# A change to a kernel

A Trainium2 kernel in raw Bass. Each change is traced through the code before it is run; then its result is given, and at the end why.

## The inputs

From the reference program:

~~~python
kernel_name = 'mk_metaformer_d1_conv_nhwc256_r2_6b6798'
~~~

The reference program's inputs, by name, type and shape:

~~~text
x: float32 [32, 32, 32, 128]
L0_conv_w_qkv: float32 [128, 384]
L0_conv_b_qkv: float32 [384]
L0_conv_w_o: float32 [128, 128]
L0_conv_b_o: float32 [128]
L0_ffn_W_gat: float32 [128, 16]
L0_ffn_att_src: float32 [4, 4]
L0_ffn_att_dst: float32 [4, 4]
L0_ffn_b_gat: float32 [16]
L0_ffn_ln_gamma: float32 [16]
L0_ffn_ln_beta: float32 [16]
L0_ffn_W1: float32 [4, 128, 256]
L0_ffn_b1: float32 [4, 256]
L0_ffn_W2: float32 [4, 256, 128]
L0_ffn_b2: float32 [4, 128]
L0_ffn_edge_index: int32 [2, 524288]
~~~

## The kernel

This version passes the check below. Parts that the changes do not touch are left out, as marked.

~~~python
from contextlib import ExitStack
import concourse.bass as bass
from concourse import mybir
F32 = mybir.dt.float32
I32 = mybir.dt.int32
BF16 = mybir.dt.bfloat16
ALU = mybir.AluOpType
ACT = mybir.ActivationFunctionType
AX_X = mybir.AxisListType.X
P = 128
BANK = 512
NODES = 32768
# ... lines 13 to 28 left out
LOOPS_AT = P - 32
# ... lines 30 to 128 left out
def place_sort(spare, steps):
# ... lines 130 to 133 left out
    for step in walk.walk():
# ... lines 135 to 154 left out
        for _ in range(n):
# ... lines 156 to 164 left out
IMAGES = 32
# ... lines 166 to 170 left out
WGRID = SIDE // WIN
SHIFT = 4
PAD = SIDE + SHIFT
HEADS = 8
HDIM = P // HEADS
PAIRS = WGRID * WGRID // 2
GROUPS = HEADS // 2
VW = 2 * (HDIM + 1)
# ... lines 179 to 183 left out
KM_DONE = 16 * HEADS
SETUP = 14
OUT_SLOTS = 2
NEG = -1.0e9
SCALE = HDIM ** -0.5
EPS_LN = 1e-6
EPS_TOKEN = 1e-5
def attention(nc, x, w_qkv, b_qkv, w_o, b_o, w_gat, att_src, att_dst, edge_index, x2_out, tnT_out, node_rows, sorted_keys):
    with ExitStack() as ctx:
        def sb(name, shape, dt=F32):
            return ctx.enter_context(nc.sbuf_tensor("attn_" + name, shape, dt))
        def ps(name, shape=(P, BANK)):
            return ctx.enter_context(nc.psum_tensor("attn_" + name, list(shape), F32))
        def sem(name):
            return ctx.enter_context(nc.semaphore("attn_" + name))
# ... lines 199 to 202 left out
        wo = sb("wo", [P, P])
        wo_turned = sb("wo_turned", [P, P])
        wfold = sb("wfold", [P, 3 * P])
        bfold = sb("bfold", [P, 4])
        wgat = sb("wgat", [P, NROW])
        wprod = sb("wprod", [P, 2, GDIM])
        bias = sb("bias", [P, 4])
        attv = sb("attv", [P, 2, GDIM])
        ident = sb("ident", [P, P])
        zero = sb("zero", [1, 1])
        minus_half = sb("minus_half", [P, TILES])
        mi = sb("mi", [P, 4, WTOK], I32)
        parity = sb("parity", [P, 1], I32)
        bases = sb("bases", [P, 2])
        masks = sb("masks", [P, 3, WTOK], BF16)
        ones = sb("ones", [P, P], BF16)
        xin = sb("xin", [P, TILES, P])
        normed = sb("normed", [P, TILES, P])
        xres = sb("xres", [P, TILES, P])
        x2 = sb("x2", [P, TILES, P])
        tnT = sb("tnT", [P, TOKENS])
        hrow = sb("hrow", [P, TILES, NROW])
        wmaj = sb("wmaj", [P, WGRID, WGRID, WTOK])
        ywin = [sb(f"ywin{i}", [P, WGRID, WGRID, WTOK]) for i in range(2)]
        obias = sb("obias", [P, P])
        orest = sb("orest", [P, P])
        oparts = [sb(f"oparts{i}", [P, P], BF16) for i in range(3)]
        osplit = sb("osplit", [P, TILES // 2, P], BF16)
        all_ones = sb("all_ones", [P, P], BF16)
        qT = [[sb(f"qT{s}{h}", [P, BANK]) for h in range(2)] for s in range(2)]
        kT = [[sb(f"kT{s}{h}", [P, BANK]) for h in range(2)] for s in range(2)]
        km = [sb(f"km{s}", [P, 2, HEADS // 2, HWIN, WTOK]) for s in range(2)]
        vx = [sb(f"vx{s}", [P, 2 * PAIRS, GROUPS, VW]) for s in range(2)]
        S = [sb(f"S{i}", [P, 2, 2, HEADS // 2, WTOK]) for i in range(RING_S)]
# ... lines 237 to 242 stand in the diff
        nw = [sb(f"nw{i}", [P, 8, TILES]) for i in range(2)]
        score_bank = ps("score", [P, 2, BANK])
        turn_bank = ps("turn", [P, 2, BANK])
        out_bank = ps("out", [P, OUT_SLOTS, BANK])
        misc = [ps("misc0"), ps("misc1")]
        s_w = sem("s_w")
        s_c = sem("s_c")
        s_cv = sem("s_cv")
        s_full = [sem("s_full0"), sem("s_full1")]
        s_free = [sem("s_free0"), sem("s_free1")]
        s_xin = sem("s_xin")
        s_xres = sem("s_xres")
        s_xn = sem("s_xn")
        s_tn = sem("s_tn")
        s_km = [[sem(f"s_km{s}{r}") for r in range(2)] for s in "ab"]
        s_kz = sem("s_kz")
        s_stat = [sem("s_statf"), sem("s_statc")]
        s_sc = sem("s_sc")
        s_mx = sem("s_mx")
        s_sub = sem("s_sub")
        s_exp = sem("s_exp")
        s_pt = sem("s_pt")
# ... lines 265 to 270 stand in the diff
        s_tst = sem("s_tst")
        s_hst = sem("s_hst")
        s_moment = [sem("s_momentf"), sem("s_momentc")]
        s_dev = sem("s_dev")
        s_dst = sem("s_dst")
        s_src = sem("s_src")
        s_keys = sem("s_keys")
        s_loops = sem("s_loops")
        s_sort = sem("s_sort")
        s_upper = sem("s_upper")
        s_store = sem("s_store")
        SLOT_TASKS = [["Av0", "Bv0"],
                      ["Ak1", "Bk1", "Aq1"],
                      ["Bq1", "Av1", "Bv1"],
                      ["FT0", "FT1", "Ao1", "Bo1"],
# ... lines 286 to 292 stand in the diff
        FIRST_STEP, LAST_STEP = -2, IMAGES + 5
        SLOT_US = 7.8
        def spare(slot):
            k, j = divmod(slot, PAIRS)
            n = k + FIRST_STEP
            if n < 0:
                return 3.0 if n == -1 and j > 0 else 0.0
            two = LAG["B"] <= n < IMAGES
            busy = (2.5 if two else 1.5) + 0.8
            busy += (0.7, 0.7, 0.7, 0.7, 3.6, -0.6, -0.9, 1.7)[j]
            return SLOT_US - (0.0 if two else 1.5) - busy
        def mask_of(j, e):
            below, right = j // 2 == WGRID - 1, j % 2 == 1 and e == 1
            return {(False, False): None, (False, True): 0, (True, False): 1, (True, True): 2}[(below, right)]
        turns, turn_tasks, transfers, sort_operations = place_sort(spare, PAIRS)
        def active(what, n):
            return 0 <= n - LAG[what] < IMAGES
        def tasks_of(n, j):
            return [t for t in SLOT_TASKS[j] if active(t, n)] + turn_tasks.get((n - FIRST_STEP) * PAIRS + j, [])
        place = {}
        for n in range(FIRST_STEP, LAST_STEP):
            for j in range(PAIRS):
                for t in tasks_of(n, j):
                    i = len(place)
                    place[t if t[0] == "S" else (t, n - LAG[t])] = (i % 2, i // 2 + 1)
        def where(n, task):
            return place[task if task[0] == "S" else (task, n - LAG[task])]
        def wait_full(eng, task, m):
            b, k = place[task, m]
            eng.wait_ge(s_full[b], k)
        def wait_free(eng, task, m):
            b, k = place[task, m]
            eng.wait_ge(s_free[b], k)
        def later(n, j, slots):
            return (n, j - slots) if j >= slots else (n - 1, j - slots + PAIRS)
        def streams(n):
            return [s for s in "AB" if active(s, n)]
        def span(n):
            on = streams(n)
            return STREAM[on[0]], STREAM[on[-1]] + 1
# ... lines 333 to 338 left out
        def _(sp):
# ... lines 340 to 350 left out
            sp.dma_start(obias[:, :], b_o.rearrange("(o d) -> o d", o=1).to_broadcast([P, P])).then_inc(s_w, 16)
            sp.dma_start(attv[:, 0, :], att_src.rearrange("(o h) e -> o (h e)", o=1).to_broadcast([P, GDIM])).then_inc(s_w, 16)
            sp.dma_start(attv[:, 1, :], att_dst.rearrange("(o h) e -> o (h e)", o=1).to_broadcast([P, GDIM])).then_inc(s_w, 16)
            sp.dma_start(keys[0][:, :].bitcast(I32), edge_index[1, :].rearrange("(p c) -> p c", p=P)).then_inc(s_dst, 16)
            sp.dma_start(keys[1][:, :].bitcast(I32), edge_index[0, :].rearrange("(p c) -> p c", p=P)).then_inc(s_src, 16)
            def own_rows(s, m, h):
                st = STREAM[s]
                wait_free(sp, f"{s}k{h}", m)
                if m > 0:
                    sp.wait_ge(s_sc, (m - 1 + LAG[s]) * PAIRS + 4 * h + 4)
                for head in range(HEADS):
                    lo = head * HDIM
                    sp.dma_start(km[st][lo:lo + HDIM, h, head % (HEADS // 2), :, :].rearrange("p w k -> p (w k)"),
                                 kT[st][h][lo:lo + HDIM, :]).then_inc(s_km[st][h], 16)
# ... lines 365 to 378 left out
            for n in steps:
                for transfer in transfers.pop(n - FIRST_STEP, ()):
                    sorted_part(*transfer)
                for s in streams(n):
                    own_rows(s, n - LAG[s], 1)
                if 0 < n + 2 < IMAGES:
                    load_x(n + 2)
                if active("CZ0", n):
                    m = n - LAG["CZ0"]
                    if m > 0:
                        wait_full(sp, "CZ0", m - 1)
                        wait_full(sp, "CZ1", m - 1)
                    sp.dma_start(xres[:, :, :], x[m].rearrange("(j r) c d -> (r c) j d", j=TILES)).then_inc(s_xres, 16)
                if active("Ak0", n):
                    own_rows("A", n - LAG["Ak0"], 0)
                if active("CH0", n):
                    m = n - LAG["CH0"]
                    wait_free(sp, "CH0", m)
                    sp.dma_start(node_rows[m].rearrange("(j p) d -> p j d", p=P), hrow[:, :, :]).then_inc(s_hst, 16)
                if active("Bk0", n):
                    own_rows("B", n - LAG["Bk0"], 0)
                if active("CZ0", n):
                    m = n - LAG["CZ0"]
                    wait_free(sp, "CZ0", m)
                    wait_free(sp, "CZ1", m)
                    sp.dma_start(x2_out[m].rearrange("(j p) d -> p j d", p=P), x2[:, :, :]).then_inc(s_x2st, 16)
                if active("CT0", n):
                    m = n - LAG["CT0"]
                    wait_free(sp, "CT0", m)
                    wait_free(sp, "CT1", m)
# ... lines 409 to 413 left out
            sp.wait_ge(s_x2st, 16 * IMAGES)
            sp.wait_ge(s_tst, 16 * IMAGES)
            sp.wait_ge(s_hst, 16 * IMAGES)
        @block.gpsimd
        def _(pool):
# ... lines 419 to 429 left out
            for s in range(2):
                pool.memset(vx[s][:, :, :, :].rearrange("p w g c -> p (w g c)"), 0.0).then_inc(s_c, 1)
            pool.wait_ge(s_c, 8)
            for s in range(2):
                pool.memset(vx[s][0:WTOK, :, :, HDIM:HDIM + 1], 1.0).then_inc(s_c, 1)
                pool.memset(vx[s][WTOK:P, :, :, VW - 1:VW], 1.0).then_inc(s_c, 1)
            pool.wait_ge(s_c, 12)
            pool.memset(zero[:, :], 0.0).then_inc(s_kz, 1)
            pool.memset(minus_half[:, :], -0.5).then_inc(s_c, 1)
            for s in range(2):
                pool.memset(km[s][:, :, :, :, :].rearrange("p r h w k -> p (r h w k)"), 0.0).then_inc(s_kz, 1)
            pool.wait_ge(s_c, 13)
            deviations = [0]
            def link(ins):
                ins.then_inc(s_dev, 1)
                deviations[0] += 1
                pool.wait_ge(s_dev, deviations[0])
            def deviation(k, m):
                v, half, y, h, shift, gap, square, total = (nw[k][:, i, :] for i in range(8))
                eps = (EPS_LN, EPS_TOKEN)[k]
                (mean0, sum0), (mean1, sum1) = ((st6[k][:, :, 3 * i + 1], st6[k][:, :, 3 * i + 2]) for i in range(2))
                pool.wait_ge(s_moment[k], m + 1)
                pool.tensor_tensor(shift, mean0, mean1, ALU.add)
                pool.tensor_tensor(total, sum0, sum1, ALU.add)
                link(pool.tensor_tensor(gap, mean0, mean1, ALU.subtract))
                pool.tensor_scalar(total, total, 1.0 / P, eps, ALU.mult, ALU.add)
                link(pool.tensor_tensor(square, gap, gap, ALU.mult))
                link(pool.tensor_scalar(square, square, 0.25, None, ALU.mult))
                link(pool.tensor_tensor(v, total, square, ALU.add))
                pool.tensor_scalar(half, v, -0.5, None, ALU.mult)
                link(pool.tensor_scalar(shift, shift, -0.5, None, ALU.mult))
                link(pool.tensor_tensor(y, v, minus_half[:, :], ALU.pow))
                link(pool.tensor_tensor(h, y, y, ALU.mult))
                link(pool.tensor_tensor(h, h, half, ALU.mult))
# ... lines 464 to 474 stand in the diff
            act.wait_ge(s_c, 13)
            act.wait_ge(s_fold, 1)
            act.activation(wo_turned[:, :], turn_bank[:, 0, 0:P], ACT.Copy).then_inc(s_fold, 1)
            act.activation(bfold[:, 3:4], turn_bank[:, 0, P:P + 1], ACT.Identity, bias=bias[:, 3:4]).then_inc(s_fold, 1)
            act.wait_ge(s_fold, 4)
            act.activation(wfold[:, :], turn_bank[:, 1, 0:3 * P], ACT.Copy).then_inc(s_fold, 1)
            for c in range(3):
                act.activation(bfold[:, c:c + 1], turn_bank[:, 1, 3 * P + c:3 * P + c + 1], ACT.Identity,
                               bias=bias[:, c:c + 1]).then_inc(s_fold, 1)
            act.wait_ge(s_fold, 8)
            def take(n, task):
                b, k = where(n, task)
                act.wait_ge(s_full[b], k)
                return misc[b], s_free[b]
            def queries_or_keys(n, task):
                st, h, m = STREAM[task[0]], int(task[2]), n - LAG[task]
                t, free = take(n, task)
                if m > 0:
                    if task[1] == "q":
                        act.wait_ge(s_sc, (m - 1 + LAG[task[0]]) * PAIRS + 4 * h + 4)
                    else:
                        act.wait_ge(s_km[st][h], KM_DONE * m)
                dst, col = ((qT, 0), (kT, 1))[task[1] == "k"]
                act.activation(dst[st][h][:, :], t[:, :], ACT.Identity, bias=(bias, bfold)[st][:, col:col + 1]).then_inc(free, 1)
            def values(n, task):
                st, h, m = STREAM[task[0]], int(task[2]), n - LAG[task]
                t, free = take(n, task)
                if m > 0:
                    act.wait_ge(s_pv, (n - 1) * PAIRS + 4 * h + 4)
                w = slice(PAIRS * h, PAIRS * h + PAIRS)
                src = t[:, :].rearrange("p (w g d) -> p w g d", w=PAIRS, g=GROUPS)
                act.activation(vx[st][0:WTOK, w, :, 0:HDIM], src[0:WTOK], ACT.Copy)
                act.activation(vx[st][WTOK:P, w, :, HDIM + 1:VW - 1], src[WTOK:P], ACT.Copy).then_inc(free, 1)
            def attended(n, task):
                m, h = n - LAG[task], int(task[2])
# ... lines 510 to 512 left out
                if task[0] == "B" and m > 0:
                    wait_full(act, "CZ0", m - 1)
                    wait_full(act, "CZ1", m - 1)
                for a in range(2):
# ... lines 517 to 525 left out
                    for lower in range(2):
                        rows, to = (slice(0, SHIFT), slice(SHIFT, WIN)) if lower == 0 else (slice(SHIFT, WIN), slice(0, SHIFT))
                        window = ywin[m % 2][:, (2 * h + a - 1 + lower) % WGRID, :, :].rearrange("p b (h c) -> p b h c", h=WIN)[:, :, to, :]
                        part = t[:, a * 256:(a + 1) * 256].rearrange("p (b h c) -> p b h c", b=WGRID, h=WIN)[:, :, rows, :]
                        act.activation(window[:, :, :, 0:SHIFT], part[:, :, :, SHIFT:WIN], ACT.Copy)
                        act.activation(window[:, 0:WGRID - 1, :, SHIFT:WIN], part[:, 1:WGRID, :, 0:SHIFT], ACT.Copy)
                        last = act.activation(window[:, WGRID - 1, :, SHIFT:WIN], part[:, 0, :, 0:SHIFT], ACT.Copy)
                last.then_inc(free, 1)
            def result(n, task):
                m, i = n - LAG[task], int(task[2])
# ... lines 536 to 540 left out
                act.activation(x2[:, 4 * i:4 * i + 4, :].rearrange("p j d -> p (j d)"), t[:, :], ACT.Copy).then_inc(free, 1)
            def tokens(n, task):
                m, i = n - LAG[task], int(task[2])
# ... lines 544 to 547 left out
                act.activation(tnT[:, i * BANK:(i + 1) * BANK], t[:, :], ACT.Copy).then_inc(free, 1)
            def features(n, task):
                m = n - LAG[task]
# ... lines 551 to 553 left out
                act.activation(hrow[:, :, :], t[:, 0:TILES * NROW].rearrange("p (j e) -> p j e", e=NROW), ACT.Copy
                               ).then_inc(free, 1)
            def image(n, task):
                i = int(task[2])
                t, free = take(n, task)
                for a in range(2):
                    src = t[:, a * 256:(a + 1) * 256].rearrange("p (h b c) -> p h b c", h=WIN, b=WGRID)
                    out = wmaj[:, 2 * i + a, :, :].rearrange("p b (h c) -> p h b c", h=WIN)
                    last = act.activation(out, src, ACT.Copy)
                last.then_inc(free, 1)
            def turned(n, task):
                index, q = map(int, task[1:].split("."))
                turn = turns[index]
                t, free = take(n, task)
                if turn.part == U:
                    out = upper[1 - turn.at]
                else:
                    first = turn.part * HALF + q * BANK
                    out = keys[1 - turn.at][:, first:first + BANK]
                for (src, factor), (dst, _) in zip(signs(turn.kind, t[:, 0:turn.width]), signs(turn.kind, out)):
                    last = act.activation(dst, src, ACT.Copy, scale=factor)
                last.then_inc(free, 1)
            def normalise(k, src, tiles):
                for j in tiles:
                    last = act.activation(normed[:, j, :], src[:, j, :], ACT.Identity, bias=nw[k][:, 4, j:j + 1],
                                          scale=nw[k][:, 2, j:j + 1])
                return last
            def head_normalised(n, tiles):
                m = n + 1
                act.wait_ge(s_stat[0], m + 1)
                if 0 <= n - 1 - LAG["CT0"] < IMAGES:
                    for t in ("CT0", "CT1"):
                        wait_full(act, t, n - 1 - LAG[t])
                normalise(0, xin, tiles).then_inc(s_xn, 1)
            def tail_normalised(n, tiles):
                m = n - LAG["CT0"]
                act.wait_ge(s_stat[1], m + 1)
                if active("FT0", n):
                    for t in ("FT0", "FT1"):
                        wait_full(act, t, n - LAG[t])
                elif m > 0:
                    for t in ("CT0", "CT1"):
                        wait_full(act, t, m - 1)
                normalise(1, x2, tiles).then_inc(s_tn, 1)
# ... lines 598 to 603 stand in the diff
                    if streams(k):
                        act.wait_ge(s_sub, k * PAIRS + i + 1)
                        lo, hi = span(k)
                        t = S[i % RING_S][:, :, lo:hi, :, :].rearrange("p a s h k -> p a (s h k)")
                        act.activation(t, t, ACT.Exp, scale=SCALE).then_inc(s_exp, 1)
                    k, i = later(n, j, 2)
                    if streams(k):
                        act.wait_ge(s_pt, k * PAIRS + i + 1)
                        if k > 0 or i >= 2:
                            act.wait_ge(s_pv, k * PAIRS + i - 1)
# ... lines 614 to 619 stand in the diff
                        head_normalised(n, range(TILES // 2, TILES))
                    if j == 5 and active("CT0", n):
                        tail_normalised(n, range(TILES // 2, TILES))
                    for task in tasks_of(n, j):
                        if task[0] == "S":
                            turned(n, task)
                        elif task[:2] in KINDS:
                            KINDS[task[:2]](n, task)
                    if j == 3 and active("CT0", n):
                        tail_normalised(n, range(0, TILES // 2))
        @block.tensor
        def _(pe):
            pe.wait_ge(s_w, 16 * 8)
            pe.wait_ge(s_c, 13)
            pe.transpose(turn_bank[:, 0, 0:P], wo[:, :], ident[:, :])
            pe.matmul(turn_bank[:, 0, P:P + 1], wo[:, :], bias[:, 2:3], start=True, stop=True).then_inc(s_fold, 1)
            pe.wait_ge(s_fold, 3)
            pe.matmul(turn_bank[:, 1, 0:3 * P], wo_turned[:, :], wqkv[:, :], start=True, stop=True)
            for c in range(3):
                last = pe.matmul(turn_bank[:, 1, 3 * P + c:3 * P + c + 1], wqkv[:, c * P:(c + 1) * P], bfold[:, 3:4],
                                 start=True, stop=True)
            last.then_inc(s_fold, 1)
            pe.wait_ge(s_fold, 8)
            def take(n, task):
                b, k = where(n, task)
                if k > 1:
                    pe.wait_ge(s_free[b], k - 1)
                return misc[b]
            def wait_source(s, m):
                for i in range(2):
                    wait_free(pe, f"FT{i}" if s == "A" else f"Ao{i}", m)
            def source(s, m):
                return wmaj if s == "A" else ywin[m % 2]
            def queries_or_keys(n, task):
                s, h, m = task[0], int(task[2]), n - LAG[task]
# ... lines 655 to 659 left out
            def values(n, task):
                s, h, m = task[0], int(task[2]), n - LAG[task]
# ... lines 662 to 664 left out
                wv = w[:, 2 * P:3 * P].rearrange("p (g e d) -> p e g d", g=GROUPS, e=2)
                for i in range(PAIRS):
                    a, b = divmod(PAIRS * h + i, WGRID)
# ... lines 668 to 670 left out
            def attended(n, task):
                st, h = STREAM[task[0]], int(task[2])
                t = take(n, task)
                k = n - LAG[task] + LAG[task[0]]
                pe.wait_ge(s_nrm, (k * PAIRS + 4 * h + 4) // OUT_SLOTS)
                for i in range(PAIRS // 2):
                    last = pe.transpose(t[:, i * P:(i + 1) * P], att[h][:, i, st, :], ident[:, :])
                return last
            def result(n, task):
                m, i = n - LAG[task], int(task[2])
# ... lines 681 to 691 left out
            def tiles(n, task):
                i, m = int(task[2]), n - LAG[task]
# ... lines 694 to 698 left out
            def graph_features(n, task):
                m = n - LAG[task]
# ... lines 701 to 716 left out
                return last
            KINDS = {"Aq": queries_or_keys, "Ak": queries_or_keys, "Bq": queries_or_keys, "Bk": queries_or_keys,
                     "Av": values, "Bv": values, "Ao": attended, "Bo": attended,
                     "CT": tiles, "FT": tiles, "CZ": result, "CH": graph_features}
            def scores(n, s, j):
                st, m, h = STREAM[s], n - LAG[s], j // 4
                if j % 4 == 0:
                    wait_free(pe, f"{s}q{h}", m)
                    pe.wait_ge(s_km[st][h], KM_DONE * (m + 1))
                halves = [slice(a * P // 2, (a + 1) * P // 2) for a in range(2)]
                out = [score_bank[e * WTOK:(e + 1) * WTOK, a, st * BANK // 2:(st + 1) * BANK // 2] for e in range(2) for a in range(2)]
                mask = [mask_of(j, e) if s == "B" else None for e in range(2)]
                for e in range(2):
                    w = (2 * j + e) % PAIRS
                    for a in range(2):
                        last = pe.matmul(out[2 * e + a], qT[st][h][halves[a], w * WTOK:(w + 1) * WTOK],
                                         km[st][halves[a], h, :, w, :], start=True, stop=mask[e] is None)
                for e in range(2):
                    if mask[e] is not None:
                        for a in range(2):
                            last = pe.matmul(out[2 * e + a], ones[halves[a], halves[a]],
                                             masks[halves[a], mask[e], :].unsqueeze(1).to_broadcast([P // 2, HEADS // 2, WTOK]),
                                             start=False, stop=True)
                return last
            def turn(n, j):
                pe.wait_ge(s_exp, n * PAIRS + j + 1)
                if n * PAIRS + j > 0:
                    pe.wait_ge(s_pte, n * PAIRS + j)
                for s in streams(n):
                    st = STREAM[s]
                    for g in range(GROUPS):
                        a, h = divmod(2 * g, HEADS // 2)
                        src = S[j % RING_S][:, a, st, h:h + 2, :].rearrange("p h k -> p (h k)")
                        last = pe.transpose(turn_bank[:, st, g * P:(g + 1) * P], src, ident[:, :])
# ... lines 751 to 757 stand in the diff
                    if j % 4 == 0:
                        wait_free(pe, f"{s}v{j // 4}", m)
                    for g in range(GROUPS):
                        for e in range(2):
                            c = st * GROUPS * VW + g * VW
                            last = pe.matmul(out_bank[e * WTOK:(e + 1) * WTOK, j % OUT_SLOTS, c:c + VW],
                                             pT[j % 2][:, st, g, e * WTOK:(e + 1) * WTOK], vx[st][:, 2 * j + e, g, :],
                                             start=True, stop=True)
                last.then_inc(s_pv, 1)
            for n in steps:
                if n == LAG["B"]:
                    pe.wait_ge(s_cv, SETUP)
                for j in range(PAIRS):
                    if streams(n):
                        if n * PAIRS + j > 0:
                            pe.wait_ge(s_sub, n * PAIRS + j)
                        for s in streams(n):
                            last = scores(n, s, j)
                        last.then_inc(s_sc, 1)
                    k, i = later(n, j, 2)
                    if streams(k):
                        turn(k, i)
                    k, i = later(n, j, 3)
                    if streams(k):
                        weigh(k, i)
                    for task in tasks_of(n, j):
                        kind = turned if task[0] == "S" else KINDS[task[:2]]
                        kind(n, task).then_inc(s_full[where(n, task)[0]], 1)
        @block.vector
        def _(dve):
            dve.wait_ge(s_c, 6)
            cv = [0]
            def link(ins):
                ins.then_inc(s_cv, 1)
# ... lines 792 to 813 left out
            for i in range(3):
                row = slice(32 * i, 32 * i + 1)
                last = dve.tensor_copy(osplit[row, :, :], oparts[i][row, :].unsqueeze(1).to_broadcast([1, TILES // 2, P]))
# ... lines 817 to 825 left out
            def make_keys():
                dst, src = keys[0][:, :].bitcast(I32), keys[1][:, :].bitcast(I32)
                dve.wait_ge(s_dst, 16)
                dve.wait_ge(s_src, 16)
                dve.tensor_tensor(src, dst, src, ALU.bitwise_xor).then_inc(s_keys, 1)
                dve.wait_ge(s_keys, 1)
                for h in range(2):
                    for c in range(2):
                        part, k = dst[:, h * HALF + c:(h + 1) * HALF:2], h ^ c
                        dve.tensor_scalar(part, part, bases[:, k:k + 1], None, ALU.add).then_inc(s_keys, 1)
                dve.wait_ge(s_keys, 5)
                for h in range(2):
                    part = slice(h * HALF, (h + 1) * HALF)
                    dve.scalar_tensor_tensor(out=src[:, part], in0=dst[:, part], scalar=NODE_BITS, in1=src[:, part],
# ... lines 840 to 850 left out
            def sorting():
# ... lines 852 to 862 left out
                for step in walk.walk():
                    if walk.operations(step)[0] and walk.count:
                        dve.wait_ge(s_sort, walk.count)
                    if step[0] == "rows":
                        _, bit, level = step
# ... lines 868 to 876 left out
                                turned, kept = (first, second) if u else (second, first)
                                yield smaller(low, turned, kept, -1.0).then_inc(s_sort, 1)
                                yield larger(high, turned, kept, -1.0).then_inc(s_sort, 1)
                    elif step[0] == "compare":
                        _, part, bit, falling = step
                        first, second = pairs(lying(part, walk.at[part]), bit)
                        low, high = pairs(lying(part, 1 - walk.at[part]), bit)
                        if falling:
                            low, high = high, low
                        yield smaller(low, first, second).then_inc(s_sort, 1)
                        yield larger(high, first, second).then_inc(s_sort, 1)
                    elif step[0] == "take":
                        t = [t for t in turns[:walk.turns] if t.part == step[1]][-1]
                        for b in range(2):
                            in_bank = [place[name][1] for name in t.tasks if place[name][0] == b]
                            if in_bank:
                                dve.wait_ge(s_free[b], max(in_bank))
                    elif step[0] == "join":
                        lo = LOOPS_AT
                        last = lying(B, walk.at[B])[lo:P, :]
                        yield smaller(lying(B, 1 - walk.at[B])[lo:P, :], last, loops[lo:P, :]).then_inc(s_sort, 1)
                        yield larger(loops[lo:P, :], last, loops[lo:P, :]).then_inc(s_sort, 1)
                    elif step[0] == "cross":
                        a, b = lying(A, walk.at[A]), lying(B, walk.at[B])
                        low, high = lying(A, 1 - walk.at[A]), lying(B, 1 - walk.at[B])
                        if step[1]:
                            lo = LOOPS_AT
                            yield smaller(low[0:lo, :], a[0:lo, :], b[0:lo, :]).then_inc(s_sort, 1)
                            yield smaller(low[lo:P, :], a[lo:P, :], high[lo:P, :]).then_inc(s_sort, 1)
                            yield larger(high[0:lo, :], a[0:lo, :], b[0:lo, :]).then_inc(s_sort, 1)
                            dve.wait_ge(s_sort, walk.count + 2)
                            yield larger(high[lo:P, :], a[lo:P, :], high[lo:P, :]).then_inc(s_sort, 1)
                        else:
                            yield smaller(low, a, b).then_inc(s_sort, 1)
# ... lines 911 to 931 stand in the diff
                scores = score_bank[:, :, lo * BANK // 2:hi * BANK // 2].rearrange("p a (g k) -> p a g k", k=WTOK)
                top = mx[:, j, :, lo:hi, :].rearrange("p a s h -> p a (s h)")
                dve.wait_ge(s_sc, k + 1)
                if k >= RING_S:
                    dve.wait_ge(s_pt, k + 1 - RING_S)
                dve.tensor_reduce(top, scores, AX_X, ALU.max).then_inc(s_mx, 1)
                dve.wait_ge(s_mx, k + 1)
                dve.tensor_tensor(S[j % RING_S][:, :, lo:hi, :, :].rearrange("p a s h k -> p a (s h) k"), scores,
                                  top.unsqueeze(3).to_broadcast([P, 2, (hi - lo) * HEADS // 2, WTOK]), ALU.subtract).then_inc(s_sub, 1)
            for n in steps:
                for j in range(PAIRS):
# ... lines 943 to 954 stand in the diff
                    if n == -1 and j == 0:
                        make_keys()
# ... lines 957 to 962 stand in the diff
                        statistics(1, x2, range(TILES), n - LAG["CZ0"])
            for _ in sort:
                pass
CHUNKS = 64
TC = ROWS // CHUNKS
HC = EDGES // P // CHUNKS
EXPERTS = 4
HIDDEN = 256
HB = HIDDEN // P
UNIT = NODES // CHUNKS
UTILES = UNIT // P
LOW = -1.0e38
HI = NODES // P
MCH, LCH, ACH = 0, GHEADS, 2 * GHEADS
WIDE = 8
RING = 2 * WIDE
CONSTANTS = 9
EH = GDIM // GHEADS
VCH = NROW - LCH
def edges(nc, sorted_keys, node_rows, edge_index, tnT, W1, b1, W2, b2, state_rows, expert_out, endi):
    with ExitStack() as ctx:
        def sb(name, shape, dt=F32):
            return ctx.enter_context(nc.sbuf_tensor("edge_" + name, shape, dt))
        def ps(name):
            return ctx.enter_context(nc.psum_tensor("edge_" + name, [P, BANK], F32))
        def sem(name):
            return ctx.enter_context(nc.semaphore("edge_" + name))
        key = [sb(f"key{b}", [P, 2, TC], I32) for b in range(2)]
        dst = sb("dst", [P, 2, TC], I32)
        low = sb("low", [P, TC], I32)
        node = sb("node", [P, TC], I32)
        src = [sb(f"src{b}", [P, TC], I32) for b in range(2)]
        start = [sb(f"start{b}", [P, TC]) for b in range(2)]
        keep = [sb(f"keep{b}", [P, TC]) for b in range(2)]
# ... lines 997 to 1106 left out
        def _(dve):
# ... lines 1108 to 1124 left out
            def decode(b, i, at):
# ... lines 1126 to 1131 left out
                link(dve.tensor_scalar(dst[:, :, :], key[b][:, :, :], NODE_BITS, None, ALU.logical_shift_right), at)
                dve.tensor_tensor(start[b][:, :], dst[:, 0, :], dst[:, 1, :], ALU.not_equal)
                dve.tensor_scalar(low[:, :], key[b][:, 1, :], NODES - 1, None, ALU.bitwise_and)
                link(dve.tensor_scalar(node[:, :], dst[:, 1, :], float(KEY_BASE), None, ALU.subtract), at)
# ... lines 1136 to 1146 left out
            def math(b, i, at):
# ... lines 1148 to 1160 left out
                link(dve.tensor_tensor(adm[:, :, :], by_head(g[:, :, G2:]), start[b][:, :].unsqueeze(1).to_broadcast(bc), ALU.mult), at)
# ... lines 1162 to 1172 left out
                dve.scalar_tensor_tensor(out=w[:, 0], in0=w[:, 0], scalar=0.0, in1=neg[b][:, :].unsqueeze(1).to_broadcast(bc),
# ... lines 1174 to 1178 left out
                link(dve.tensor_tensor(msg[:, :, :, :], g[:, :, 0:GDIM].rearrange("p t (h e) -> p h e t", h=GHEADS),
                                       we.unsqueeze(2).to_broadcast([P, GHEADS, GDIM // GHEADS, TC]), ALU.mult), at)
# ... lines 1181 to 1186 left out
            def counts(b, i, at):
# ... lines 1188 to 1194 left out
                for t in range(0, HC, WIDE):
# ... lines 1196 to 1198 left out
                    dve.tensor_tensor(oh[:, r:r + WIDE, :, :].rearrange("p t k n -> p (t k) n"),
                                      iota.unsqueeze(1).to_broadcast([P, 3 * WIDE, P]),
                                      dlf[:, t:t + WIDE, :].rearrange("p t k -> p (t k)").unsqueeze(2).to_broadcast([P, 3 * WIDE, P]),
# ... lines 1202 to 1204 left out
            def split_bias():
# ... lines 1206 to 1218 left out
                for k in range(3):
                    row = slice(32 * k, 32 * k + 1)
# ... lines 1221 to 1229 left out
            def end_rows():
                step(dve.tensor_scalar(nost[:, :], fmin[:, :], 0.0, LOW, ALU.is_lt, ALU.mult))
                step(dve.tensor_copy(x3[:, 2, :], nost[:, :].to_broadcast([P, VCH])))
# ... lines 1233 to 1248 left out
            def carried(o):
                dve.tensor_copy(x3[:, 0, 0:GHEADS], o[:, TC, MCH:LCH])
                dve.tensor_copy(x3[:, 0, GHEADS:].rearrange("p (h e) -> p h e", e=EH), o[:, TC, MCH:LCH].unsqueeze(2).to_broadcast([P, GHEADS, EH]))
# ... lines 1252 to 1267 left out
                step(dve.tensor_copy(mo[:, GHEADS:].rearrange("p (h e) -> p h e", e=EH), old[:, MCH:LCH].unsqueeze(2).to_broadcast([P, GHEADS, EH])))
# ... lines 1269 to 1299 left out
        def _(sp):
# ... lines 1301 to 1314 left out
            sp.dma_start(b2r[:, :], b2.rearrange("(o e) d -> o (e d)", o=1).to_broadcast([P, EXPERTS * P])).then_inc(s_w, 16)
# ... lines 1316 to 1340 left out
        def _(pool):
# ... lines 1342 to 1374 left out
        def _(act):
            act.wait_ge(s_w, 64)
            def body(b, i):
# ... lines 1378 to 1386 left out
                act.activation(yo[b][:, :, :].rearrange("p t d -> p (t d)"), ybank[:, :, :].rearrange("p t d -> p (t d)"),
                               ACT.Copy).then_inc(s_y, 1)
# ... lines 1389 to 1397 left out
        def _(pe):
# ... lines 1399 to 1439 left out
def combine(nc, state_rows, ix, expert_out, x2_rows, b_gat, gamma, beta, out):
# ... lines 1441 to 1445 left out
    assert sum(SIZES) == IMAGES
    with ExitStack() as ctx:
        def sb(name, shape, dt=F32):
            return ctx.enter_context(nc.sbuf_tensor("comb_" + name, shape, dt))
        def sem(name):
            return ctx.enter_context(nc.semaphore("comb_" + name))
# ... lines 1452 to 1490 left out
        def _(sp):
            for k, v in enumerate((b_gat, gamma, beta)):
                sp.dma_start(par[:, k, :], v.rearrange("(o e) -> o e", o=1).to_broadcast([P, GDIM])).then_inc(s_in, 16)
# ... lines 1494 to 1499 left out
            for m in range(IMAGES):
                sp.wait_ge(s_res, m + 1)
                sp.dma_start(out[m].rearrange("(j p) d -> p j d", p=P), res[m % BUFS][:, :, :]).then_inc(s_st[m % BUFS], 16)
                if m + BUFS < IMAGES:
                    load(m + BUFS)
            for b in range(BUFS):
                sp.wait_ge(s_st[b], 16 * len(range(b, IMAGES, BUFS)))
        @block.scalar
        def _(act):
# ... lines 1509 to 1513 left out
        def _(pe):
            pe.wait_ge(s_ident, 2)
            for m in range(IMAGES):
# ... lines 1517 to 1527 left out
        def _(pool):
# ... lines 1529 to 1540 left out
        def _(dve):
# ... lines 1542 to 1547 left out
            def gates(k):
                N = SIZES[k] * TILES
                rows = [sum(SIZES[i] for i in range(k + 1) if i % 2 == k % 2) * TILES]
                def by_token(t, n=GDIM):
                    return t.unsqueeze(2).to_broadcast([P, N, n])
                def by_feature(x):
                    return par[:, x, :].unsqueeze(1).to_broadcast([P, N, GDIM])
# ... lines 1555 to 1557 left out
                link(dve.reciprocal(l[:, 0:N, :], l[:, 0:N, :]))
                link(dve.tensor_tensor(agg[:, 0:N, :, :], srow[k % 2][:, 0:N, ACH:].rearrange("p t (h e) -> p t h e", e=EH),
                                       l[:, 0:N, :].unsqueeze(3).to_broadcast([P, N, GHEADS, EH]), ALU.mult))
# ... lines 1561 to 1593 left out
                link(dve.reciprocal(mx[:, 0:N], mx[:, 0:N]))
                link(dve.tensor_tensor(share[:, 0:N, :], gate[:, 0:N, :], by_token(mx[:, 0:N], EXPERTS), ALU.mult))
            def weigh(k, m):
# ... lines 1597 to 1600 left out
                dve.tensor_tensor(parts, parts, share[:, at:at + TILES, :].unsqueeze(3).to_broadcast([P, TILES, EXPERTS, P]),
# ... lines 1602 to 1616 left out
            for m in range(IMAGES - 2, IMAGES):
                result(m)
def window_attention_graph_experts(nc, x, w_qkv, b_qkv, w_o, b_o, w_gat, att_src, att_dst, b_gat,
# ... lines 1620 to 1623 left out
    x2_rows = dram("x2_rows", (IMAGES, TOKENS, P))
    tokens_t = dram("tokens_t", (IMAGES, P, TOKENS))
    node_rows = dram("node_rows", (IMAGES, TOKENS, NROW))
    state_rows = dram("state_rows", (SORTED + P, NROW))
    expert_out = dram("expert_out", (IMAGES, TOKENS // UNIT, UNIT, EXPERTS * P))
# ... lines 1629 to 1636 left out
def kernel(**inputs):
# ... lines 1638 to 1646 left out
    out = nc.dram_tensor("out", (IMAGES, TOKENS, P), F32, kind="ExternalOutput").ap()
# ... lines 1648 to 1650 left out
~~~

## The check

Each version is built for the chip and then run in the instruction-level simulator with its race detector on. The run must end, and the outputs must be finite and agree with the reference within bounds. A version can fail by a data race, a semaphore race, a deadlock, NaN or inf, wrong values, a read of memory that it has not written, or a refusal by the build. The simulator fills memory that was never written with NaN and refuses most reads of bytes that still belong to an earlier tile.

## Change 1, to the kernel above

~~~diff
--- before.py
+++ after.py
@@ -237,6 +237,7 @@
         mx = sb("mx", [P, PAIRS, 2, 2, HEADS // 2])
         pT = [sb(f"pT{i}", [P, 2, GROUPS, P]) for i in range(2)]
         att = [sb(f"att{h}", [P, PAIRS // 2, 2, P]) for h in range(2)]
+        oraw = [sb(f"oraw{i}", [P, OUT_SLOTS, 2 * GROUPS * VW]) for i in range(2)]
         rsum = [sb(f"rsum{i}", [P, OUT_SLOTS, 2 * HEADS]) for i in range(2)]
         attB = sb("attB", [P, SIDE, SIDE])
         st6 = [sb(f"st6{i}", [P, TILES, 6]) for i in range(2)]
@@ -265,6 +266,7 @@
         s_pte = sem("s_pte")
         s_pv = sem("s_pv")
         s_recip = sem("s_recip")
+        s_oc = sem("s_oc")
         s_fold = sem("s_fold")
         s_nrm = sem("s_nrm")
         s_x2st = sem("s_x2st")
@@ -286,7 +288,7 @@
                       ["Ak0", "Aq0"],
                       ["CH0", "CZ0"],
                       ["Bk0", "Bq0", "CZ1"],
-                      ["Ao0", "Bo0", "CT0", "CT1"]]
+                      ["CT0", "CT1", "Ao0", "Bo0"]]
         LAG = {"Av0": 0, "Bv0": 2, "Ak1": 0, "Bk1": 2, "Aq1": 0, "Bq1": 2, "Av1": 0, "Bv1": 2,
                "FT0": -1, "FT1": -1, "Ao1": 1, "Bo1": 3, "Ak0": -1, "Aq0": -1, "CH0": 5,
                "Bk0": 1, "Bq0": 1, "CZ0": 3, "CZ1": 3, "Ao0": 0, "Bo0": 2, "CT0": 4, "CT1": 4, "A": 0, "B": 2}
@@ -464,11 +466,29 @@
                 link(pool.tensor_scalar(h, h, 1.5, None, ALU.add))
                 link(pool.tensor_tensor(y, y, h, ALU.mult))
                 pool.tensor_tensor(shift, shift, y, ALU.mult).then_inc(s_stat[k], 1)
+            def normalised_output(n, j):
+                lo, hi = span(n)
+                k = (n * PAIRS + j) // OUT_SLOTS
+                pool.wait_ge(s_oc, k + 1)
+                pool.wait_ge(s_recip, k + 1)
+                if j % 4 == 0:
+                    for s in streams(n):
+                        if n - LAG[s] > 0:
+                            wait_full(pool, f"{s}o{j // 4}", n - LAG[s] - 1)
+                o = oraw[k % 2][:, :, lo * GROUPS * VW:hi * GROUPS * VW].rearrange("p j (h d) -> p j h d", d=HDIM + 1)
+                r = rsum[k % 2][:, :, lo * HEADS:hi * HEADS]
+                dst = att[j // 4][:, j % 4:j % 4 + OUT_SLOTS, lo:hi, :].rearrange("p j s (h d) -> p j (s h) d", h=HEADS)
+                pool.tensor_tensor(dst, o[:, :, :, 0:HDIM], r.unsqueeze(3).to_broadcast([P, OUT_SLOTS, (hi - lo) * HEADS, HDIM]),
+                                   ALU.mult).then_inc(s_nrm, 1)
             for n in steps:
-                if 0 <= n + 2 < IMAGES:
-                    deviation(0, n + 2)
-                if active("CZ0", n):
-                    deviation(1, n - LAG["CZ0"])
+                for j in range(PAIRS):
+                    k, i = later(n, j, 3)
+                    if streams(k) and i % OUT_SLOTS == OUT_SLOTS - 1:
+                        normalised_output(k, i + 1 - OUT_SLOTS)
+                    if j == 4 and 0 <= n + 2 < IMAGES:
+                        deviation(0, n + 2)
+                    if j == 7 and active("CZ0", n):
+                        deviation(1, n - LAG["CZ0"])
         @block.scalar
         def _(act):
             act.wait_ge(s_w, 16 * 8)
@@ -598,6 +618,14 @@
             KINDS = {"Aq": queries_or_keys, "Ak": queries_or_keys, "Bq": queries_or_keys, "Bk": queries_or_keys,
                      "Av": values, "Bv": values, "Ao": attended, "Bo": attended,
                      "CZ": result, "CT": tokens, "FT": image, "CH": features}
+            def outputs(n, j):
+                lo, hi = span(n)
+                k = (n * PAIRS + j) // OUT_SLOTS
+                act.wait_ge(s_pv, n * PAIRS + j + OUT_SLOTS)
+                if k >= 2:
+                    act.wait_ge(s_nrm, k - 1)
+                own = slice(lo * GROUPS * VW, hi * GROUPS * VW)
+                act.activation(oraw[k % 2][:, :, own], out_bank[:, :, own], ACT.Copy).then_inc(s_oc, 1)
             for n in steps:
                 for j in range(PAIRS):
                     k, i = later(n, j, 1)
@@ -614,6 +642,9 @@
                         lo, hi = span(k)
                         act.activation(pT[i % 2][:, lo:hi, :, :].rearrange("p s g q -> p (s g q)"),
                                        turn_bank[:, lo:hi, :].rearrange("p s c -> p (s c)"), ACT.Copy).then_inc(s_pte, 1)
+                    k, i = later(n, j, 3)
+                    if streams(k) and i % OUT_SLOTS == OUT_SLOTS - 1:
+                        outputs(k, i + 1 - OUT_SLOTS)
                     if j == 1 and active("FT0", n):
                         head_normalised(n, range(0, TILES // 2))
                     if j == 2 and active("FT0", n):
@@ -751,7 +782,7 @@
                 last.then_inc(s_pt, 1)
             def weigh(n, j):
                 if j % OUT_SLOTS == 0 and n * PAIRS + j > 0:
-                    pe.wait_ge(s_nrm, (n * PAIRS + j) // OUT_SLOTS)
+                    pe.wait_ge(s_oc, (n * PAIRS + j) // OUT_SLOTS)
                 pe.wait_ge(s_pte, n * PAIRS + j + 1)
                 for s in streams(n):
                     st, m = STREAM[s], n - LAG[s]
@@ -911,21 +942,14 @@
                             yield larger(high, a, b).then_inc(s_sort, 1)
                     elif step[0] == "upper":
                         dve.wait_ge(s_upper, 32)
-            def normalised_output(n, j):
-                dve.wait_ge(s_pv, n * PAIRS + j + OUT_SLOTS)
+            def row_sums(n, j):
                 lo, hi = span(n)
                 k = (n * PAIRS + j) // OUT_SLOTS
-                o = out_bank[:, :, lo * GROUPS * VW:hi * GROUPS * VW].rearrange("p j (h d) -> p j h d", d=HDIM + 1)
-                r = rsum[k % 2][:, :, lo * HEADS:hi * HEADS]
-                if j % 4 == 0:
-                    for s in streams(n):
-                        if n - LAG[s] > 0:
-                            wait_full(dve, f"{s}o{j // 4}", n - LAG[s] - 1)
-                dve.reciprocal(r, o[:, :, :, HDIM]).then_inc(s_recip, 1)
-                dve.wait_ge(s_recip, k + 1)
-                dst = att[j // 4][:, j % 4:j % 4 + OUT_SLOTS, lo:hi, :].rearrange("p j s (h d) -> p j (s h) d", h=HEADS)
-                dve.tensor_tensor(dst, o[:, :, :, 0:HDIM], r.unsqueeze(3).to_broadcast([P, OUT_SLOTS, (hi - lo) * HEADS, HDIM]),
-                                  ALU.mult).then_inc(s_nrm, 1)
+                dve.wait_ge(s_oc, k + 1)
+                o = oraw[k % 2][:, :, lo * GROUPS * VW:hi * GROUPS * VW].rearrange("p j (h d) -> p j h d", d=HDIM + 1)
+                if k >= 2:
+                    dve.wait_ge(s_nrm, k - 1)
+                dve.reciprocal(rsum[k % 2][:, :, lo * HEADS:hi * HEADS], o[:, :, :, HDIM]).then_inc(s_recip, 1)
             def less_maximum(n, j):
                 k = n * PAIRS + j
                 lo, hi = span(n)
@@ -943,12 +967,6 @@
                     if streams(n):
                         less_maximum(n, j)
                     sorts = sort_operations.get((n - FIRST_STEP) * PAIRS + j, 0)
-                    k, i = later(n, j, 3)
-                    if streams(k) and i % OUT_SLOTS == OUT_SLOTS - 1:
-                        for _ in range(sorts // 2):
-                            next(sort)
-                        sorts -= sorts // 2
-                        normalised_output(k, i + 1 - OUT_SLOTS)
                     if j == 4 and 0 <= n + 2 < IMAGES:
                         dve.wait_ge(s_xin, 16 * (n + 2) + 16)
                         statistics(0, xin, range(TILES), n + 2)
@@ -957,6 +975,9 @@
                         sort = sorting()
                     for _ in range(sorts):
                         next(sort)
+                    k, i = later(n, j, 3)
+                    if streams(k) and i % OUT_SLOTS == OUT_SLOTS - 1:
+                        row_sums(k, i + 1 - OUT_SLOTS)
                     if j == 7 and active("CZ0", n):
                         for i in range(2):
                             wait_free(dve, f"CZ{i}", n - LAG["CZ0"])
~~~

### Trace

1. Hunks in order.
- New SBUF `oraw[0..1]`, shape [128, 2, 272] fp32 (`GROUPS`=4, `VW`=34).
- New semaphore `s_oc`.
- Slot 7 of `SLOT_TASKS` becomes CT0, CT1, Ao0, Bo0; this alters `place`, hence the `misc` banks and the `s_full`/`s_free` counts.
- GpSimd gains `normalised_output` (reads `oraw`, `rsum`; writes `att`; increments `s_nrm`); `deviation(0)` goes to j=4, `deviation(1)` to j=7.
- ScalarE gains `outputs`: `out_bank` to `oraw`, increments `s_oc`, called at odd i.
- TensorE `weigh` waits on `s_oc` instead of `s_nrm`.
- VectorE `normalised_output` becomes `row_sums` (reads `oraw`, writes `rsum`, increments `s_recip`), placed after the sorts.

2. Numbers. `PAIRS`=8 (eight slots, `spare` lists eight). `streams(k)` holds for k=0..33, so groups g=(k·8+j)//2 run 0..135 without gaps. `later(n,j,3)` with odd i fires at j=4 (g=4n), j=6 (4n+1), and j=0, j=2 of step n+1 (4n+2, 4n+3).

3. Legality and space. The pool multiply takes `oraw`, `rsum`, `att`, all SBUF; the Trainium skill, PSUM page, bars GpSimd from PSUM, and no PSUM operand appears. `dst` merges `(s h)`: s steps 128, h steps 16 × 8 heads, so they merge; three free dims [2, 8 or 16, 16]. `oraw` adds 2×2×272×4 = 4352 bytes a partition. The total cannot be formed: `RING_S`, `keys` and other tensors are left out.

4. Is `out_bank` safe? `outputs` waits `s_pv >= n*PAIRS+j+OUT_SLOTS`: g=0 waits 2, both `weigh` calls done. `weigh(0,2)` waits `s_oc >= 1`, the copy finished; `weigh(33,6)` waits 135. ScalarE is now the only reader, over columns `own`, the same range the old VectorE read used: 0:136 for k=0,1, 0:272 in the middle, 136:272 for k=32,33.

5. `oraw` ring. Written for g after `s_nrm >= g-1`, meaning pool finished group g-2, which used the same buffer. VectorE's read of g-2 precedes that too, as pool waited `s_recip >= g-1` first. Readers wait `s_oc >= g+1` and slice the same `span` that was written.

6. `rsum` ring. `row_sums` waits `s_nrm >= k-1` before overwriting; pool waits `s_recip >= k+1` before reading. One incrementing engine per semaphore, one increment per group; `s_nrm` is raised by pool only now.

7. `att`. Pool writes `att[0]` slots 0:2 at g=4k after `wait_full(pool, "Ao0", m-1)`, placed at (k-1, 7), and Bo0 likewise. Slots 2:4 follow in the next group behind the same sequencer wait. `att[1]` at g=4k+2 (pool at (k+1,0)) waits Ao1 of image k-1, placed at step k, j=3. TensorE's `attended` waits `s_nrm >= 4k+2` for h=0 and `4k+4` for h=1: groups 4k+1 and 4k+3 complete.

8. Deadlock question: pool now blocks on `s_moment` between normalisations. Pool order in step n: norm(4n-2) j0, norm(4n-1) j2, norm(4n) j4, `deviation(0,n+2)` j4, norm(4n+1) j6, `deviation(1,n-3)` j7.
- `deviation(0)` needs VectorE `statistics(0)` at (n,4), behind `s_xin` (SP loads x(n+2) in step n, after `own_rows(s,·,1)`, which needs Ak1, Bk1 at j=1). These do not wait on later pool work.
- norm(4n) needs `row_sums` at VectorE (n,4), after statistics and sorts, needing `s_oc` from ScalarE (n,4), needing `weigh(n,1)` at TensorE (n,4). TensorE issues `weigh` before its tasks; ScalarE issues `outputs` before its tasks. VectorE (n,4) `less_maximum` needs `scores` (n,4), earlier on TensorE. No cycle.
- TensorE (n,3) Ao1 needs `s_nrm >= 4n`: norm(4n-1) at pool (n,2), needing `row_sums` at VectorE (n,2). Earlier slot.

9. The tail chain. `deviation(1, n-3)` at pool (n,7) waits VectorE `statistics(1)` at (n,7), which waits CZ0, CZ1 free (ScalarE slots 5, 6 of step n). Its `s_stat[1]` value m+1 is awaited by `tail_normalised` at ScalarE (n+1,3), m=n+1-4. norm(4n+2) at pool (n+1,0) sits behind it; ScalarE `outputs` at (n+1,0) waits `s_nrm >= 4n+1`, from (n,4). Fine. `s_stat[0]`: `head_normalised(n)` at (n,1) waits m+1=n+2, from `deviation(0,n+1)` at pool (n-1,4). At n=-1 it comes from step -2, j=4, where `0 <= n+2` holds.

10. Sorts before `row_sums`. A "take" step waits `s_free` of a turn task, which ScalarE's `turned` raises. Could a take in slot (n,j) await a turn that TensorE issues behind a wait on that slot's `row_sums`? At (n,6) `row_sums(4n+1)` gates Ao0 at (n,7); a take at j=6 on a turn at slot 7 would hang. Such a take would also have blocked `less_maximum(n,7)`, not Ao0, in the old code, but the old code already ran `sorts // 2` before the normalisation. For a same-slot turn: ScalarE (n,6) `outputs` needs only `s_nrm >= 4n` and TensorE's turn needs earlier sorts; neither needs `row_sums(4n+1)`. `place_sort` is mostly left out, so placement of takes against later slots is not decidable; the printed lines show no cycle.

11. Reordered slot 7. CT0, CT1 need `s_tn` from ScalarE (n,3), (n,5). Lost transitive orders? `attended` B on ScalarE waits CZ full explicitly. `normed` reuse: `head_normalised` waits CT full by name. `place` lookups follow the new order on every engine, since `place` is built from `tasks_of`. TensorE's Av0 at (n+1,0) uses `wait_source`, by name.

12. Waits that left VectorE: `s_pv`, `wait_full` on Ao/Bo, `s_recip`. Did ScalarE lean on them? `pT` overwrite waits `s_pv` directly; `values` waits `s_pv` directly; `S` overwrite waits `s_pt` directly. `nw[k]` rewriting by `deviation(0,n+2)`: ScalarE reads `nw[0]` for image n+1 at (n,1),(n,2). Pool (n,4) first passes norm(4n), waiting `s_oc` from ScalarE (n,4), issued later; completion also follows through `s_moment`, whose path (`load_x`, `statistics`) is left out and unchanged. `st6` rewriting by VectorE at (n+1,4) against pool reads at (n,4): `s_stat[0]` to ScalarE (n+1,1), and `row_sums` via `s_oc` at (n+1,2), order it. For `st6[1]`: pool reads at (n,7); VectorE `row_sums` at (n+1,4) waits `s_oc` after ScalarE's `s_stat[1]` wait at (n+1,3). In steps 35 and beyond CZ is inactive past m=31 (n=34); at n=34 `wait_free` CZ passes through ScalarE after that wait.

13. Pool neighbours. The Trainium skill, GPSIMD page, warns consecutive Pool instructions are no barrier across cores; the new multiply reads nothing pool wrote and `deviation` touches only `nw`, `st6`.

14. Weighing. No race, semaphore fault or cycle follows from the printed lines. Open items: the SBUF total and sort placement. The riskiest new access is the `oraw` overwrite, closed by `act.wait_ge(s_nrm, k - 1)`. The forecast is a pass.

Verdict before the run: it passes the check (chance of passing: 77 in 100).

### Result

The version passed the check. It also gave the right result on a Trainium2 chip.

## Why change 1 passed

A near version failed with a data race:

~~~text
PsumBankConflict: PSUM bank conflict (core 0): DVE READ(attn_out) and the earlier Activation READ(attn_out) both use PSUM bank 4, partitions 0-31, and nothing orders them: the earlier instruction is Activation instruction #46 and engine DVE is only synchronized with Activation instructions through #39.
Prior Instruction I-4064 : ACT Activation wait:S[attn_s_pv]>=2 out=[dt.float32@attn_oraw0_set:[[544, 128], [272, 2], [1, 136]]] in=[dt.float32@attn_out_set:[[1024, 128], [512, 2], [1, 136]], 0, 1, 0] func=ActivationFunctionType.Copy  update:S[attn_s_oc]++1
[cut]
~~~

From that version to this one:

~~~diff
--- before.py
+++ after.py
@@ -784,5 +784,4 @@
                 if j % OUT_SLOTS == 0 and n * PAIRS + j > 0:
                     pe.wait_ge(s_oc, (n * PAIRS + j) // OUT_SLOTS)
-                    pe.wait_ge(s_recip, (n * PAIRS + j) // OUT_SLOTS)
                 pe.wait_ge(s_pte, n * PAIRS + j + 1)
                 for s in streams(n):
@@ -945,8 +944,8 @@
                         dve.wait_ge(s_upper, 32)
             def row_sums(n, j):
-                dve.wait_ge(s_pv, n * PAIRS + j + OUT_SLOTS)
                 lo, hi = span(n)
                 k = (n * PAIRS + j) // OUT_SLOTS
-                o = out_bank[:, :, lo * GROUPS * VW:hi * GROUPS * VW].rearrange("p j (h d) -> p j h d", d=HDIM + 1)
+                dve.wait_ge(s_oc, k + 1)
+                o = oraw[k % 2][:, :, lo * GROUPS * VW:hi * GROUPS * VW].rearrange("p j (h d) -> p j h d", d=HDIM + 1)
                 if k >= 2:
                     dve.wait_ge(s_nrm, k - 1)
@@ -969,10 +968,4 @@
                         less_maximum(n, j)
                     sorts = sort_operations.get((n - FIRST_STEP) * PAIRS + j, 0)
-                    k, i = later(n, j, 3)
-                    if streams(k) and i % OUT_SLOTS == OUT_SLOTS - 1:
-                        for _ in range(sorts // 2):
-                            next(sort)
-                        sorts -= sorts // 2
-                        row_sums(k, i + 1 - OUT_SLOTS)
                     if j == 4 and 0 <= n + 2 < IMAGES:
                         dve.wait_ge(s_xin, 16 * (n + 2) + 16)
@@ -983,4 +976,7 @@
                     for _ in range(sorts):
                         next(sort)
+                    k, i = later(n, j, 3)
+                    if streams(k) and i % OUT_SLOTS == OUT_SLOTS - 1:
+                        row_sums(k, i + 1 - OUT_SLOTS)
                     if j == 7 and active("CZ0", n):
                         for i in range(2):
~~~

The easiest place to break was `out_bank`, once its evacuation moved to ScalarE. It holds because `outputs` is its only reader: `row_sums` takes `o = oraw[k % 2][...]` from SBUF behind `dve.wait_ge(s_oc, k + 1)`, and `weigh` rewrites the banks only behind `pe.wait_ge(s_oc, (n * PAIRS + j) // OUT_SLOTS)`.

In the near version `row_sums` still read `o = out_bank[...]` behind `dve.wait_ge(s_pv, n * PAIRS + j + OUT_SLOTS)`, the count that `outputs` also waits for (`attn_s_pv>=2` on I-4064, group 0, 136 columns). Both engines were released together and nothing ordered them. The DVE read of `attn_out` in the message is likely that reciprocal; its line is cut. The extra `s_recip` wait held TensorE back but did not separate the two readers.

The rule comes from the Trainium skill, "PSUM — Partial Sum Buffer": two engines on one bank and quadrant collide, read against read included, and readers can get wrong data. The message agrees. In the kernel before the change VectorE was the sole reader, and `weigh` waited on `s_nrm`.

The trace in hindsight. Step 4 decided it: ScalarE as sole reader of `out_bank`, with the `s_oc` wait in `weigh`. Step 13 is false in "`deviation` touches only `nw`, `st6`": it also reads `minus_half`; the multiply does not touch that tensor, so the finding stands. The result settles the two doubts left open: the SBUF total fits (step 3) and the sort placement forms no cycle (step 10). Steps 10 and 12 rested on left-out lines (`place_sort`, `load_x`, `statistics`), and step 11 on the unprinted bodies of TensorE's `tiles` and `values`. Step 12 is also too wide: `streams` is empty before n=0, so no norm(4n) precedes `deviation(0, n + 2)` at n=-1, and VectorE runs no `row_sums` before `statistics(0, ...)` in steps -1 and 0. At n=-1 the printed lines leave both orders to the left-out `load_x` path; in step 0 `less_maximum` at j=4 gives the order through `s_sc`, because `scores` waits there for Aq1, which ScalarE issues after its `s_stat[0]` wait.

To carry over. When the evacuation of a PSUM bank moves to another engine, list every remaining reader of that bank. Two engines released by the same semaphore count are unordered unless something else orders them, and unordered reads of one PSUM bank and quadrant by two engines collide.
